# A change to a kernel

A Trainium2 kernel in raw Bass. Each change is traced through the code before it is run; then its result is given, and at the end why.

## The inputs

The reference program's inputs, by name, type and shape:

~~~text
L0_attn_hidden_states: float32 [4, 512, 512]
L0_attn_attention_mask: int32 [2, 1024]
L0_attn_ln_g: float32 [512]
L0_attn_ln_b: float32 [512]
L0_attn_Wq: float32 [512, 512]
L0_attn_bq: float32 [512]
L0_attn_Wqa: float32 [512, 512]
L0_attn_bqa: float32 [512]
L0_attn_Wk: float32 [512, 512]
L0_attn_bk: float32 [512]
L0_attn_Wka: float32 [512, 512]
L0_attn_bka: float32 [512]
L0_attn_Wv: float32 [512, 512]
L0_attn_bv: float32 [512]
L0_ffn_gate_w: int32 [2048, 512]
L0_ffn_gate_scale: float32 [2048]
L0_ffn_up_w: int32 [2048, 512]
L0_ffn_up_scale: float32 [2048]
L0_ffn_down_w: int32 [512, 2048]
L0_ffn_down_scale: float32 [512]
L1_attn_Wq: float32 [512, 2048]
L1_attn_Wk: float32 [512, 2048]
L1_attn_Wv: float32 [512, 2048]
L1_attn_Wz: float32 [512, 2048]
L1_attn_Wa: float32 [512, 16]
L1_attn_Wb: float32 [512, 16]
L1_attn_conv_q_w: float32 [2048, 4]
L1_attn_conv_k_w: float32 [2048, 4]
L1_attn_conv_v_w: float32 [2048, 4]
L1_attn_norm_w: float32 [2048]
L1_attn_Wout: float32 [2048, 512]
L1_ffn_Wg: float32 [8, 512, 512]
L1_ffn_Wu: float32 [8, 512, 512]
L1_ffn_Wd: float32 [8, 512, 512]
L1_ffn_Wr: float32 [512, 8]
L1_ffn_temperature: float32 [1]
~~~

## The kernel

This version passes the check below. Parts that the changes do not touch are left out, as marked.

~~~python
import math
from contextlib import ExitStack, contextmanager
import numpy as np
import concourse.bass as bass
from concourse import mybir
F32 = mybir.dt.float32
F32R = mybir.dt.float32r
I32 = mybir.dt.int32
ALU = mybir.AluOpType
ACT = mybir.ActivationFunctionType
AX = mybir.AxisListType
P = 128
BATCH, SEQ, HID = 4, 512, 512
TOK = BATCH * SEQ
KC = HID // P
NTT = TOK // P
TPB = SEQ // P
# ... lines 18 to 27 left out
def product(pe, out, left, right, first=True, last=True):
    n = len(left)
    for k in range(n):
# ... lines 31 to 33 left out
        done = pe.matmul(out, ll, rh, start=False, stop=last and k == n - 1)
# ... lines 35 to 44 left out
def wait_apart(eng, sem, value):
    eng.wait_ge(sem, value)
    if not isinstance(value, int):
        eng.nop(nofuse=True)
class Chain:
    def __init__(self, eng, sem, base=0, apart=False):
        self.eng, self.sem, self.n, self.base, self.apart = eng, sem, 0, base, apart
    def link(self, ins):
        ins.then_inc(self.sem, 1)
        self.n += 1
        (wait_apart if self.apart else type(self.eng).wait_ge)(self.eng, self.sem, self.base + self.n)
# ... lines 56 to 59 left out
class Norm(Part):
    def __init__(self, nc, ctx, name, mem, rows=None, banks=None, normalise=True, rms=None, store=None):
        sem = Sems(nc, name)
        self.mem, self.normalise, self.turn, self.rms, self.store = mem, normalise, banks is not None, rms, store
# ... lines 64 to 68 left out
        if rms:
# ... lines 70 to 72 left out
            self.s_root = sem("root")
            self.s_res = sem("res")
# ... lines 75 to 81 left out
        self.s_turn = sem("turn")
# ... lines 83 to 87 left out
    def load(self, sp, g):
        for t in range(TPB):
            sp.dma_start(self.res[t], self.saved[:, bass.ds((g * TPB + t) * HID, HID)]).then_inc(self.s_res, 16)
# ... lines 91 to 93 left out
    def sync(self, sp):
# ... lines 95 to 98 left out
        if self.store is not None:
# ... lines 100 to 104 left out
            sp.wait_ge(self.s_store, 16 * BATCH)
    def statistics(self, dve, g):
        if self.rms:
            wait_apart(dve, self.s_res, (g + 1) * (16 * TPB))
            for t in range(TPB):
                dve.scalar_tensor_tensor(self.row(g, t), self.row(g, t), self.ms[:, bass.ds(g * TPB + t, 1)],
                                         self.res[t], op0=ALU.mult, op1=ALU.add).then_inc(self.s_sum, 1)
# ... lines 112 to 118 left out
        dve.tensor_scalar(self.std[:, :], self.mv[:, :, 1], LN_EPS, None, ALU.add).then_inc(self.s_var, 1)
# ... lines 120 to 127 left out
    def vector(self, dve):
        dve.sem_inc(self.s_lo, TPB)
        if self.rms:
            dve.tensor_reduce(self.ms[:, :], self.ssum.rearrange("p (j h) -> p j h", h=HEADS), AX.X,
                              ALU.add).then_inc(self.s_ms, 1)
            dve.wait_ge(self.s_ms, 1)
            dve.tensor_scalar(self.ms[:, :], self.ms[:, :], 1.0 / (HEADS * HDIM), RMS_EPS,
                              ALU.mult, ALU.add).then_inc(self.s_ms, 1)
# ... lines 136 to 146 left out
        with dve.Fori(0, BATCH - 1) as g:
# ... lines 148 to 156 left out
        for t in range(TPB):
            remainder(BATCH - 1, t)
# ... lines 159 to 163 left out
    def root(self, pool, g):
        wait_apart(pool, self.s_var, g + 1)
        pool.tensor_tensor(self.rstd[:, :], self.std[:, :], self.mem["minus_half"][:, 0:TPB],
                           ALU.pow).then_inc(self.s_std, 1)
    def gpsimd(self, pool):
# ... lines 169 to 172 left out
        if self.normalise:
            with pool.Fori(0, BATCH) as g:
                self.root(pool, g)
    def scalar(self, act):
        if self.turn:
            with act.Fori(0, BATCH) as g:
# ... lines 179 to 184 left out
    def tensor(self, pe):
        if self.turn:
            with pe.Fori(0, BATCH) as g:
# ... lines 188 to 195 left out
def gated_units(nc, name, mem, w_gate, w_up, w_down, units, before, name_after, scales=None, expert_weight=None,
                store=None):
    x_tok, xT_hi, xT_lo = mem["x_tok"], mem["xT_hi"], mem["xT_lo"]
    quantised = scales is not None
    with phase(nc) as ctx:
        sem = Sems(nc, name)
        def sb(what, shape, dt=F32):
            return ctx.enter_context(nc.sbuf_tensor(f"{name}_{what}", shape, dt))
        def bank(what):
            return ctx.enter_context(nc.psum_tensor(f"{name}_{what}", [P, 512], F32))
# ... lines 206 to 220 left out
        G = [bank(f"G{r}") for r in range(2)]
        U = [bank(f"U{r}") for r in range(2)]
        D = [bank(f"D{r}") for r in range(TPB)]
# ... lines 224 to 232 left out
        s_hhi = sem("hhi")
        s_hlo = sem("hlo")
# ... lines 235 to 241 left out
        after = Norm(nc, ctx, name_after, mem, store=store)
        NB = 2
        CH = FPU * BATCH
        def rotated(eng, before, body):
            before()
            with eng.Fori(0, units // 2 - 1) as i:
                body(i, False)
            body(units // 2 - 1, True)
        def weight_split_hi(act, pair, u, p):
            for m in range(3):
                if quantised:
                    act.wait_ge(s_deq, u * 3 + (m + 1))
                elif m == 0:
                    act.wait_ge(s_raw[p], pair * 48 + 48)
                act.activation(w_hi[p][m][:, :], flat[p][m], ACT.Copy).then_inc(s_whi, 1)
        with nc.Block() as block:
            @block.sync
            def _(sp):
                if quantised:
                    for t, src in ((scale_gate, scales[0]), (scale_up, scales[1]), (scale_down, scales[2])):
                        sp.dma_start(t[:, :], src).then_inc(s_const, 16)
                def load(u, p):
                    for m, w in enumerate((w_gate, w_up, w_down)):
                        src = w[u, :, :] if isinstance(u, int) else w[bass.ds(u, 1), :, :].rearrange("a p n -> (a p) n")
                        sp.dma_start(raw[p][m][:, :], src).then_inc(s_raw[p], 16)
# ... lines 267 to 273 left out
                with sp.Fori(1, units // 2) as i:
# ... lines 275 to 279 left out
            def _(pe):
                for part in ahead:
                    part.tensor(pe)
                pe.sem_inc(s_ahead, 1)
                pe.sem_inc(s_d, 2 * TPB)
                def gate_up(u, t, p):
# ... lines 286 to 288 left out
                    for f in range(FPU):
# ... lines 290 to 292 left out
                        for m, (out, done) in enumerate(((G, s_g), (U, s_u))):
# ... lines 294 to 296 left out
                            product(pe, out[f][:, :], left, right).then_inc(done, 1)
                def down(u, t, p):
                    s = u * BATCH + t
                    pe.wait_ge(s_hlo, s * FPU + 2 + FPU)
                    for tt in range(TPB):
                        pe.wait_ge(s_acc, s * TPB + (tt + 1))
                        at = slice(tt * P, (tt + 1) * P)
                        left = [(in_hi[t % 2][:, f, at], in_lo[t % 2][:, f, at]) for f in range(FPU)]
# ... lines 305 to 307 left out
                def body(i, last):
                    steps = [(2 * i + p, t, p) for p in range(2) for t in range(BATCH)]
                    for n, step in enumerate(steps):
# ... lines 311 to 314 left out
                        down(*step)
                rotated(pe, lambda: gate_up(0, 0, 0), body)
            @block.scalar
            def _(act):
# ... lines 319 to 326 left out
                def step(u, t, p):
                    for f in range(FPU):
                        r = u * CH + (t * FPU + f)
                        act.wait_ge(s_g, r + 1)
                        wait_apart(act, s_h, r + 1)
                        if quantised:
                            sc = scale_gate[:, bass.ds(u * FPU + f, 1)]
                            act.activation(gated[f][:, :], G[f][:, :], ACT.Silu, scale=sc).then_inc(s_silu, 1)
                        else:
                            act.activation(gated[f][:, :], G[f][:, :], ACT.Silu).then_inc(s_silu, 1)
                        act.wait_ge(s_h, r + 3)
                        act.wait_ge(s_d, (u * BATCH + t) * TPB + TPB)
                        act.activation(in_hi[t % 2][:, f, :], inner[f][:, :], ACT.Copy).then_inc(s_hhi, 1)
                def body(i, last):
                    for p in range(2):
                        for t in range(BATCH):
                            step(2 * i + p, t, p)
                            if t == 1 and not (last and p):
                                act.wait_ge(s_d, (2 * i + p) * (BATCH * TPB) + 2 * TPB)
# ... lines 346 to 348 left out
            def _(pool):
                pool.sem_inc(s_hlo, 2)
# ... lines 351 to 358 left out
                def body(i, last):
                    for p in range(2):
                        for t in range(BATCH):
                            for f in range(FPU):
                                r = (2 * i + p) * CH + (t * FPU + f)
                                pool.wait_ge(s_hhi, r + 1)
                                pool.tensor_tensor(in_lo[t % 2][:, f, :], inner[f][:, :],
                                                   f32(in_hi[t % 2][:, f, :]), ALU.subtract).then_inc(s_hlo, 1)
                            if t == 1 and not (last and p):
                                weight_split_lo(2 * i + p + 1, 1 - p)
                            if last and p and t:
                                after.root(pool, t - 1)
                    if last:
                        after.root(pool, BATCH - 1)
                rotated(pool, lambda: None, body)
            @block.vector
            def _(dve):
                dve.sem_inc(s_h, NB)
                dve.sem_inc(s_acc, TPB)
                def dequantise(pair, p):
                    dve.wait_ge(s_raw[p], pair * 48 + 48)
# ... lines 380 to 382 left out
                    for f in range(FPU):
                        last = dve.scalar_tensor_tensor(flat[p][2][:, f * HID:(f + 1) * HID],
                                                        raw[p][2][:, f * HID:(f + 1) * HID], 128.0,
                                                        scale_down[:, :], op0=ALU.subtract, op1=ALU.mult)
                    last.then_inc(s_deq, 1)
                def inner_chunks(u, t, p):
                    for f in range(FPU):
# ... lines 390 to 392 left out
                        dve.wait_ge(s_hlo, r + 1)
                        if quantised:
                            ins = dve.scalar_tensor_tensor(inner[f][:, :], U[f][:, :],
                                                           scale_up[:, bass.ds(u * FPU + f, 1)], gated[f][:, :],
                                                           op0=ALU.mult, op1=ALU.mult)
                        else:
                            ins = dve.tensor_tensor(inner[f][:, :], U[f][:, :], gated[f][:, :], ALU.mult)
                        ins.then_inc(s_h, 1)
                def add(u, t, p, e):
                    for tt in range(TPB):
                        s = (u * BATCH + t) * TPB + tt
# ... lines 404 to 407 left out
                        if expert_weight is None:
                            ins = dve.tensor_tensor(row, D[tt][:, :], row, ALU.add)
                        else:
                            ins = dve.scalar_tensor_tensor(row, D[tt][:, :],
                                                           expert_weight[:, bass.ds(e + j * EXPERTS, 1)], row,
                                                           op0=ALU.mult, op1=ALU.add)
# ... lines 414 to 419 left out
                def rows_done(u, t):
                    dve.wait_ge(s_acc, (u * BATCH + t) * TPB + 2 * TPB)
                    after.rows_done(dve, t)
                def body(i, last):
                    steps = [(2 * i + p, t, p) for p in range(2) for t in range(BATCH)]
                    for n, (u, t, p) in enumerate(steps):
# ... lines 426 to 433 left out
                        add(u, t, p, i)
                    if last:
                        rows_done(u, BATCH - 1)
                rotated(dve, lambda: inner_chunks(0, 0, 0), body)
def until(eng, sem, value):
    if not isinstance(value, int) or value > 0:
        eng.wait_ge(sem, value)
def pooled_attention(nc, mem, x, w, biases):
    x_tok, ident = mem["x_tok"], mem["ident"]
    NAMES = ("q", "qa", "k", "ka", "v")
    SCALE = 1.0 / math.sqrt(HID)
    with phase(nc) as ctx:
        sem = Sems(nc, "pool")
        def sb(what, shape, dt=F32):
            return ctx.enter_context(nc.sbuf_tensor(f"pool_{what}", shape, dt))
        w_hi = {n: sb(f"w{n}_hi", [P, KC, HID], F32R) for n in NAMES}
        w_lo = {n: sb(f"w{n}_lo", [P, KC, HID], F32R) for n in NAMES}
        h_hi, h_lo = sb("h_hi", [P, KC, SEQ], F32R), sb("h_lo", [P, KC, SEQ], F32R)
        m_hi, m_lo = sb("m_hi", [P, KC, SEQ], F32R), sb("m_lo", [P, KC, SEQ], F32R)
        xn = sb("xn", [P, TPB, HID])
        hf = [sb(f"hf{j}", [P, SEQ]) for j in range(2)]
# ... lines 455 to 461 stand in the diff
        stats, mv = sb("stats", [P, TPB, 6]), sb("mv", [P, TPB, 2])
        var, rstd = sb("var", [P, TPB]), sb("rstd", [P, TPB])
        stats2, mv2 = sb("stats2", [P, TPB, 6]), sb("mv2", [P, TPB, 2])
        var2, rstd2 = sb("var2", [P, TPB]), sb("rstd2", [P, TPB])
        banks = [ctx.enter_context(nc.psum_tensor(f"pool_bank{j}", [P, SEQ], F32)) for j in range(4)]
        turned = [ctx.enter_context(nc.psum_tensor(f"pool_turned{j}", [P, TPB, P], F32)) for j in range(2)]
        back = [ctx.enter_context(nc.psum_tensor(f"pool_back{j}", [P, HID], F32)) for j in range(2)]
        G_, B_, BQ, BQA, BK, BKA, BV = (lambda k, n=n: col[:, n * KC + k:n * KC + k + 1] for n in range(7))
        staging = {"q": qf, "k": kf, "qa": mixed, "v": vf, "ka": res}
        ORDER = ("q", "k", "qa", "v", "ka")
# ... lines 472 to 478 left out
        s_ones = sem("ones")
        s_n1 = sem("n1")
        s_r1 = sem("r1")
        s_t = sem("t")
        s_hf = sem("hf")
        s_hhi, s_hlo = sem("hhi"), sem("hlo")
        s_mm = sem("mm")
# ... lines 486 to 511 stand in the diff
                view = x_tok[:, :].rearrange("p (j n) -> p j n", n=HID)
                def row(b):
                    sp.dma_start(view[:, b * TPB:(b + 1) * TPB, :],
                                 x[b, :, :].rearrange("(j p) n -> p j n", p=P)).then_inc(s_x, 16)
                    sp.wait_ge(s_x, (b + 1) * 16)
# ... lines 517 to 523 left out
                for b in range(1, BATCH):
                    row(b)
            @block.tensor
            def _(pe):
                def weights_ready(n):
                    at = ORDER.index(n)
                    pe.wait_ge(s_wlo_p if at % 2 else s_wlo_d, at // 2 + 1)
                def chunks(kind, b, rh, rl):
                    for m in range(KC):
                        at = place(kind, b, m)
                        until(pe, s_ev, at - 3)
                        product(pe, banks[m][:, :],
                                [(w_hi[kind][:, k, m * P:(m + 1) * P], w_lo[kind][:, k, m * P:(m + 1) * P])
                                 for k in range(KC)],
                                [(rh[:, k, :], rl[:, k, :]) for k in range(KC)]).then_inc(s_mm, 1)
                def turn(b):
                    pe.wait_ge(s_n1, b * N1 + N1)
                    for k in range(KC):
                        until(pe, s_hf, b * KC + (k - 1))
# ... lines 543 to 583 stand in the diff
                for n, c in ((0, 3), (1, 5)):
                    act.activation(scaled[:, n * KC:(n + 1) * KC], col[:, c * KC:(c + 1) * KC], ACT.Copy,
                                   scale=SCALE).then_inc(s_scaled, 1)
                act.wait_ge(s_scaled, 2)
                def split_hi(n):
                    act.wait_ge(s_raw[n], 16)
                    act.activation(w_hi[n][:, :, :], staging[n][:, :, :], ACT.Copy).then_inc(s_whi, 1)
                def bank(kind, b, m):
                    act.wait_ge(s_mm, place(kind, b, m) + 1)
                    return banks[m][:, :]
                def turn(b, first=False):
                    for k in range(KC):
                        act.wait_ge(s_t, b * KC + (k + 1))
                        until(act, s_hlo, b * KC + (k - 1))
                        act.activation(hf[k % 2][:, :], turned[k % 2][:, :, :].rearrange("p a b -> p (a b)"),
                                       ACT.Identity, bias=B_(k), scale=G_(k)).then_inc(s_hf, 1)
                        act.wait_ge(s_hf, b * KC + (k + 1))
# ... lines 601 to 652 stand in the diff
                def weight_lo(at):
                    n = ORDER[at]
                    pool.wait_ge(s_whi, at + 1)
                    pool.tensor_tensor(w_lo[n][:, :, :], staging[n][:, :, :], f32(w_hi[n][:, :, :]),
                                       ALU.subtract).then_inc(s_wlo_p, 1)
                def split_lo(hi_sem, lo_sem, hi, lo, src, b):
                    for m in range(KC):
                        pool.wait_ge(hi_sem, b * KC + (m + 1))
                        pool.tensor_tensor(lo[:, m, :], src(m), f32(hi[:, m, :]), ALU.subtract).then_inc(lo_sem, 1)
# ... lines 662 to 688 stand in the diff
                        x_tok[:, bass.ds(b * (TPB * HID) + t * HID, HID)]
                def weight_lo(at):
                    n = ORDER[at]
                    dve.wait_ge(s_whi, at + 1)
                    dve.tensor_tensor(w_lo[n][:, :, :], staging[n][:, :, :], f32(w_hi[n][:, :, :]),
                                      ALU.subtract).then_inc(s_wlo_d, 1)
                def first_norm(b, first=False):
                    wait_apart(dve, s_x, b * 16 + 16)
                    at = b * N1
                    for t in range(TPB):
                        dve.bn_stats(stats[:, t, :], row(b, t)).then_inc(s_n1, 1)
                    for t in range(TPB):
                        wait_apart(dve, s_n1, at + (t + 1))
                        dve.bn_aggr(mv[:, t, :], stats[:, t, :]).then_inc(s_n1, 1)
                    for t in range(TPB):
                        dve.wait_ge(s_n1, at + (TPB + t + 1))
                        dve.tensor_scalar(var[:, t:t + 1], mv[:, t, 1:2], LN_EPS, None, ALU.add).then_inc(s_n1, 1)
                    dve.wait_ge(s_r1, b + 1)
                    if not first:
                        dve.wait_ge(s_t, b * KC)
# ... lines 709 to 733 stand in the diff
                        dve.wait_ge(s_b, b * TPB + (t + 1))
                        dve.tensor_tensor(row(b, t), row(b, t), back[t % 2][:, :], ALU.add).then_inc(s_add, 1)
                        wait_apart(dve, s_add, b * TPB + (t + 3))
                        dve.bn_stats(stats2[:, t, :], row(b, t)).then_inc(s_n2, 1)
                    for t in range(TPB):
                        wait_apart(dve, s_n2, at + (t + 1))
                        dve.bn_aggr(mv2[:, t, :], stats2[:, t, :]).then_inc(s_n2, 1)
                    for t in range(TPB):
                        dve.wait_ge(s_n2, at + (TPB + t + 1))
                        dve.tensor_scalar(var2[:, t:t + 1], mv2[:, t, 1:2], LN_EPS, None, ALU.add).then_inc(s_n2, 1)
                    dve.wait_ge(s_r2, b + 1)
                    for t in range(TPB):
                        dve.tensor_scalar(row(b, t), row(b, t), mv2[:, t, 0:1], rstd2[:, t:t + 1],
                                          ALU.subtract, ALU.mult).then_inc(s_n2, 1)
                def prologue():
                    dve.memset(ones[:, :], 1.0).then_inc(s_ones, 1)
                    dve.wait_ge(s_ones, 1)
# ... lines 751 to 766 stand in the diff
        self.mem, self.w, self.n, self.n_tok = mem, w, n, n_tok
        self.by_token, self.by_feature = by_token, by_feature
        (self.w_hi, self.w_lo), (self.w_f, self.rows) = parts, plain
        self.prod, self.turned = banks
        self.s_w, self.s_hi, self.s_lo = sem("w"), sem("hi"), sem("lo")
        self.s_p = sem("p")
# ... lines 773 to 775 left out
        self.s_out = sem("out")
# ... lines 777 to 784 left out
    def sync(self, sp):
        if self.by_feature is not None:
            with sp.Fori(0, BATCH) as b:
                wait_apart(sp, self.s_r, b + 1)
                sp.dma_start(self.by_feature[:, bass.ds(b * SEQ, SEQ)], self.rows[0:self.n, :]).then_inc(self.s_out, 16)
            sp.wait_ge(self.s_out, 16 * BATCH)
    def vector(self, dve):
        n = self.n_tok
        with dve.Fori(0, BATCH) as b:
# ... lines 794 to 796 left out
        dve.wait_ge(self.s_c, BATCH)
        if self.by_feature is not None:
            dve.wait_ge(self.s_out, 16 * BATCH)
    def scalar(self, act):
        for b in range(BATCH):
            act.wait_ge(self.s_p, b + 1)
            if b:
                act.wait_ge(self.s_t, b)
                if self.by_feature is not None:
                    act.wait_ge(self.s_out, 16 * b)
            act.activation(self.rows, self.prod, ACT.Copy).then_inc(self.s_r, 1)
    def tensor(self, pe):
        xT_hi, xT_lo = self.mem["xT_hi"], self.mem["xT_lo"]
        pe.wait_ge(self.s_lo, 1)
        for b in range(BATCH):
# ... lines 812 to 823 left out
        pe.wait_ge(self.s_c, BATCH)
def lagged_attention(nc, mem, w_heads, w_out, conv, norm_w, tables, band, lag_a, lag_b, saved, before):
# ... lines 826 to 828 left out
    STEPS = HEADS * BATCH
    CONV = LAGS
    SPLIT_AT = {1: (0, 1), 2: (2, 3), 3: (4,)}
    with phase(nc) as ctx:
        sem = Sems(nc, "lag")
        def sb(what, shape, dt=F32):
            return ctx.enter_context(nc.sbuf_tensor(f"lag_{what}", shape, dt))
        def bank(what, shape=(P, SEQ)):
            return ctx.enter_context(nc.psum_tensor(f"lag_{what}", list(shape), F32))
# ... lines 838 to 860 left out
        ones = sb("ones", [P, 1])
        ssum = mem["ssum"]
        A, B = bank("A"), bank("B")
        scores = bank("scores", (P, TPB, 256))
        NORM_AT = 160
        VT, O = bank("VT"), bank("O")
        OP = [bank(f"OP{j}") for j in range(2)]
# ... lines 868 to 884 left out
        s_n2 = sem("n2")
        s_rn = sem("rn")
        s_b = sem("b")
        s_gate = sem("gate")
        s_p1 = sem("p1")
        s_p2 = sem("p2")
# ... lines 891 to 896 left out
        def slots(eng, task):
            def slot(i, c):
                steps = []
                for lag in range(4):
                    ok = not isinstance(i, int) or 0 <= 8 * i + c - lag < STEPS
                    steps.append(Step(i, c - lag) if ok else None)
                task(*steps)
            for c in range(3):
                slot(0, c)
            with eng.Fori(0, STEPS // 8 - 1) as i:
                for c in range(3, 11):
                    slot(i, c)
            for c in range(3, 11):
                slot(STEPS // 8 - 1, c)
        class Step:
            def __init__(self, i, c):
                if not isinstance(i, int):
                    self.s, self.head = i * 8 + c, i * 2 + c // BATCH
                else:
                    self.s, self.head = 8 * i + c, 2 * i + c // BATCH
                self.b, self.buf, self.wbuf = c % BATCH, c % 2, (c // BATCH) % 2
                self.known = isinstance(i, int)
            def past(self, eng, sem_, per=1, back=1):
                until(eng, sem_, (self.s - (back - 1)) * per)
            def past_apart(self, eng, sem_):
                self.past(eng, sem_)
                if not self.known:
                    eng.nop(nofuse=True)
            def now(self, eng, sem_, per=1, part=None):
                eng.wait_ge(sem_, self.s * per + (per if part is None else part))
        def next_head(st):
            return not st.known or st.head + 1 < HEADS
        def at(t, col):
            return t[:, bass.ds(col, 1)]
        with nc.Block() as block:
            @block.sync
            def _(sp):
                def load(head):
                    one = slice(head, head + 1) if isinstance(head, int) else bass.ds(head, 1)
# ... lines 936 to 941 left out
                for t, src in ((cos_sin[:, :, :].rearrange("p a n -> p (a n)"), tables), (band_t[:, :], band),
                               (conv_t[:, :], conv), (norm_t[:, :], norm_w)):
                    sp.dma_start(t, src).then_inc(s_const, 16)
# ... lines 945 to 947 left out
                def task(f, l1, l2, l3):
                    if f:
# ... lines 950 to 954 left out
                        src = lag_b[slice(row, row + 1) if isinstance(row, int) else bass.ds(row, 1),
                                    f.b * SEQ:(f.b + 1) * SEQ]
                        sp.dma_start(b_row[:, 0:SEQ], src.to_broadcast([P, SEQ])).then_inc(s_b, 16)
# ... lines 958 to 967 left out
            def _(pe):
                def projection(st, n, out, done):
                    cols = slice(st.b * SEQ, (st.b + 1) * SEQ)
                    product(pe, out[:, :],
                            [(w_hi[st.wbuf][:, n, k, :], w_lo[st.wbuf][:, n, k, :]) for k in range(KC)],
                            [(xT_hi[:, k, cols], xT_lo[:, k, cols]) for k in range(KC)]).then_inc(done, 1)
# ... lines 974 to 979 left out
                def task(f, l1, l2, l3):
# ... lines 981 to 988 left out
                    if l2:
                        l2.now(pe, s_p2)
# ... lines 991 to 1021 left out
                    if l1:
                        l1.now(pe, s_sqr, 2)
                        l1.past(pe, s_p1)
                        for n in range(2):
                            for t in range(TPB):
                                col = NORM_AT + n * TPB + t
                                pe.matmul(scores[:, 0, col:col + 1], squares[:, n, t * P:(t + 1) * P], ones[:, :],
# ... lines 1029 to 1047 left out
            def _(act):
                def split_hi(head, buf, mats):
                    act.wait_ge(s_raw, head * 32 + 32)
                    for n in mats:
                        if n < 4:
                            act.activation(w_hi[buf][:, n, :, :], raw[:, n, :, :], ACT.Copy).then_inc(s_whi, 1)
                        else:
                            act.activation(wo_hi[buf][:, :], raw_out[:, :], ACT.Copy).then_inc(s_whi, 1)
# ... lines 1056 to 1058 left out
                split_hi(0, 0, range(5))
# ... lines 1060 to 1062 left out
                def task(f, l1, l2, l3):
                    if f:
                        for n, (done, src, out) in enumerate(((s_q, A, s_sq), (s_k, B, s_sk))):
                            f.now(act, done)
                            f.past(act, s_cqk, 8, 2)
                            act.activation(act_in[n][f.buf][:, PAD:], src[:, :], ACT.Silu).then_inc(out, 1)
# ... lines 1069 to 1080 left out
                    if l1:
                        l1.now(act, s_b, 16)
                        l1.past_apart(act, s_p1)
                        for t in range(TPB):
                            tok = l1.b * TPB + t
                            last = act.activation(gate[:, t, :], b_row[:, t * P:t * P + BAND], ACT.Tanh,
                                                  scale=at(lag_a, l1.head + tok * HEADS))
# ... lines 1088 to 1125 left out
            def _(pool):
                def split_lo(head, buf, mats):
                    for n in mats:
                        pool.wait_ge(s_whi, head * 5 + (n + 1))
                        if n < 4:
                            pool.tensor_tensor(w_lo[buf][:, n, :, :], raw[:, n, :, :], f32(w_hi[buf][:, n, :, :]),
                                               ALU.subtract).then_inc(s_wlo, 1)
                        else:
                            pool.tensor_tensor(wo_lo[buf][:, :], raw_out[:, :], f32(wo_hi[buf][:, :]),
                                               ALU.subtract).then_inc(s_wlo, 1)
# ... lines 1136 to 1139 left out
                def task(f, l1, l2, l3):
                    if f:
                        f.past(pool, s_s, 1, 2)
                        for n, (c, out) in enumerate(((cq, rot_q[f.buf][:, 0:SEQ]), (ck, rot_k[f.buf][:, :]))):
                            f.now(pool, s_cqk, 8, 7 + n)
                            pool.tensor_tensor(out, c[:, :], cos_sin[:, 0, :], ALU.mult).then_inc(s_cos, 1)
# ... lines 1146 to 1148 left out
                    if l1:
# ... lines 1150 to 1153 left out
                        pool.tensor_tensor(prob[:, :, :], prob[:, :, :],
                                           band_t[:, :].unsqueeze(1).to_broadcast([P, TPB, BAND]),
                                           ALU.mult).then_inc(s_p2, 1)
# ... lines 1157 to 1163 left out
            def _(dve):
                for part in ahead:
                    part.vector(dve)
                dve.sem_inc(s_acc, 2)
# ... lines 1168 to 1173 left out
                dve.memset(ones[:, :], 1.0).then_inc(s_init, 1)
                dve.tensor_scalar(lag_a, lag_a, 0.5, None, ALU.mult).then_inc(s_init, 1)
# ... lines 1176 to 1182 left out
                def task(f, l1, l2, l3):
# ... lines 1184 to 1202 left out
                    if l2:
                        l2.now(dve, s_ot)
                        l2.now(dve, s_sz)
                        dve.scalar_tensor_tensor(y[:, :], O[:, :], at(norm_t, l2.head), y[:, :],
                                                 op0=ALU.mult, op1=ALU.mult).then_inc(s_y, 1)
                    if l3:
                        for t in range(TPB):
# ... lines 1210 to 1212 left out
                            dve.tensor_tensor(row, OP[t % 2][:, :], row, ALU.add).then_inc(s_acc, 1)
                    if f:
                        for n, (rot, sw) in enumerate(((rot_q[f.buf][:, 0:SEQ], swapped[0]),
                                                       (rot_k[f.buf][:, :], swapped[1]))):
                            f.now(dve, s_swap[n], 32)
                            dve.tensor_tensor(sw[:, :], sw[:, :], cos_sin[:, 1, :], ALU.mult).then_inc(s_rot, 1)
                        for n, (rot, sw) in enumerate(((rot_q[f.buf][:, 0:SEQ], swapped[0]),
# ... lines 1220 to 1222 left out
                            dve.tensor_tensor(rot, rot, sw[:, :], ALU.add).then_inc(s_rot, 1)
                    if l1:
                        l1.now(dve, s_s)
                        l1.past(dve, s_rn)
                        dve.tensor_scalar(norm2[:, :], scores[:, 0, NORM_AT:NORM_AT + 2 * TPB], 1e-24, None,
                                          ALU.max).then_inc(s_n2, 1)
                        l1.now(dve, s_gate)
                        l1.past(dve, s_o)
                        dve.scalar_tensor_tensor(prob[:, :, :], gate[:, :, :], 1.0, scores[:, :, 0:BAND],
                                                 op0=ALU.add, op1=ALU.mult).then_inc(s_p1, 1)
# ... lines 1233 to 1235 left out
class Route(Part):
    CENTER, LOWER, UPPER = 1.0 / math.e, 0.5 - math.log(4.0 / 3.0), 0.5
    def __init__(self, nc, ctx, logits, temperature, number):
        sem = Sems(nc, "route")
# ... lines 1240 to 1244 left out
        self.key, self.picked, self.both, self.left = (tile(n) for n in ("key", "picked", "both", "left"))
        self.best, self.total, self.none, self.some = (small(n, [P, NTT]) for n in ("best", "total", "none", "some"))
        self.num, self.temp, self.inv_t = small("num", [P, EXPERTS]), small("temp", [P, 1]), small("inv_t", [P, 1])
        self.s_in, self.s_own, self.s_t = sem("in"), sem("own"), sem("t")
# ... lines 1249 to 1251 left out
    def early(self, sp):
        sp.dma_start(self.num, self.number).then_inc(self.s_in, 16)
        sp.dma_start(self.temp, self.temperature.rearrange("(a n) -> a n", a=1).to_broadcast([P, 1])).then_inc(self.s_in, 16)
# ... lines 1255 to 1262 left out
    def vector(self, dve):
        inh, dist, zone, wz, fb, out = self.inh, self.dist, self.zone, self.wz, self.fb, self.out
        key, picked, both, left = self.key, self.picked, self.both, self.left
# ... lines 1266 to 1269 left out
        dve.reciprocal(self.inv_t, self.temp).then_inc(self.s_t, 1)
        step = Chain(dve, self.s_own).link
# ... lines 1272 to 1274 left out
        step(dve.scalar_tensor_tensor(zone, inh, UPPER, zone, op0=ALU.is_le, op1=ALU.mult))
# ... lines 1276 to 1306 left out
def program(nc, a, out):
    lag_b = nc.dram_tensor("lag_b_scratch", [2 * HEADS, TOK], F32, kind="Internal").ap()
# ... lines 1309 to 1347 left out
def kernel(**inputs):
# ... lines 1349 to 1404 left out
    result = run_bass_kernel_spmd(nc, [host], core_ids=[0])
    return result.results[0]["out"].reshape(BATCH, SEQ, HID)
~~~

## The check

Each version is built for the chip and then run in the instruction-level simulator with its race detector on. The run must end, and the outputs must be finite and agree with the reference within bounds. A version can fail by a data race, a semaphore race, a deadlock, NaN or inf, wrong values, a read of memory that it has not written, or a refusal by the build. The simulator fills memory that was never written with NaN and refuses most reads of bytes that still belong to an earlier tile.

## Change 1, to the kernel above

~~~diff
--- before.py
+++ after.py
@@ -455,7 +455,7 @@
         qf, kf, vf = sb("qf", [P, KC, SEQ]), sb("kf", [P, KC, SEQ]), sb("vf", [P, KC, SEQ])
         mixed, res = sb("mixed", [P, KC, SEQ]), sb("res", [P, KC, SEQ])
         expw = [sb(f"expw{j}", [P, SEQ]) for j in range(KC)]
-        cum = sb("cum", [P, SEQ])
+        cum = [sb(f"cum{j}", [P, SEQ]) for j in range(2)]
         ones = sb("ones", [P, 1])
         col = sb("col", [P, 7 * KC])
         scaled = sb("scaled", [P, 2 * KC])
@@ -486,26 +486,34 @@
         s_ev = sem("ev")
         s_qhi, s_qlo = sem("qhi"), sem("qlo")
         s_mhi, s_mlo = sem("mhi"), sem("mlo")
-        s_p1 = sem("p1")
-        s_p2 = sem("p2")
+        s_step = {k: sem(f"step_{k}") for k in ("qa", "ka")}
+        s_gain = {k: sem(f"gain_{k}") for k in ("qa", "ka")}
+        s_out = {k: sem(f"out_{k}") for k in ("qa", "ka")}
         s_b = sem("b")
         s_add = sem("add")
         s_n2 = sem("n2")
         s_r2 = sem("r2")
         N1 = 4 * TPB
         N2 = 4 * TPB
-        ROW = 6 * KC
+        ROW = 4 * KC
         FRONT, SLOT = 3 * KC, 5 * KC
         def place(kind, b, m):
-            if kind in ("v", "ka"):
-                return FRONT + b * SLOT + ("v", "ka").index(kind) * KC + m
-            n = ("q", "k", "qa").index(kind) * KC + m
-            return n if isinstance(b, int) and b == 0 else FRONT + (b - 1) * SLOT + 2 * KC + n
+            if isinstance(b, int) and b == 0 and kind in ("q", "k", "qa"):
+                return ("q", "k", "qa").index(kind) * KC + m
+            if isinstance(b, int) and b == BATCH - 1 and kind == "ka":
+                return FRONT + b * SLOT + KC + m
+            own = b if kind in ("v", "ka") else b - 1
+            return FRONT + own * SLOT + ("v", "q", "ka", "k", "qa").index(kind) * KC + m
+        def step(b, m, n):
+            return b * ROW + (m // 2 * 8 + n * 2 + m % 2)
         def in_slots(eng, prologue, slot):
             prologue()
-            with eng.Fori(0, BATCH - 1) as i:
+            slot(0, 1)
+            with eng.Fori(1, BATCH - 1) as i:
                 slot(i, i + 1)
             slot(BATCH - 1, None)
+        def later(b):
+            return not isinstance(b, int) or b > 0
         with nc.Block() as block:
             @block.sync
             def _(sp):
@@ -543,41 +551,44 @@
                         for t in range(TPB):
                             last = pe.transpose(turned[k % 2][:, t, :], xn[:, t, k * P:(k + 1) * P], ident[:, :])
                         last.then_inc(s_t, 1)
-                def queries_and_keys(b, first=False):
-                    if first:
-                        weights_ready("q")
+                def queries(b):
                     pe.wait_ge(s_hlo, b * KC + KC)
                     chunks("q", b, h_hi, h_lo)
-                    if first:
-                        weights_ready("k")
-                    chunks("k", b, h_hi, h_lo)
                 def query_weights(b):
                     pe.wait_ge(s_qlo, b * KC + KC)
                     chunks("qa", b, m_hi, m_lo)
                 def prologue():
                     turn(0)
-                    queries_and_keys(0, True)
+                    weights_ready("q")
+                    queries(0)
+                    weights_ready("k")
+                    chunks("k", 0, h_hi, h_lo)
                     weights_ready("qa")
                     query_weights(0)
                     weights_ready("v")
                     weights_ready("ka")
-                def slot(b, nxt):
-                    chunks("v", b, h_hi, h_lo)
-                    pe.wait_ge(s_mlo, b * KC + KC)
-                    chunks("ka", b, m_hi, m_lo)
-                    if nxt is not None:
-                        turn(nxt)
-                        queries_and_keys(nxt)
-                    pe.wait_ge(s_p2, b * ROW + (ROW + 1))
+                def turn_back(b):
+                    pe.wait_ge(s_out["ka"], b * KC + KC)
                     for t in range(TPB):
                         pe.wait_ge(s_add, b * TPB + (t + 1))
                         for m in range(KC):
                             last = pe.transpose(back[t % 2][:, m * P:(m + 1) * P], res[:, m, t * P:(t + 1) * P],
                                                 ident[:, :])
                         last.then_inc(s_b, 1)
+                def slot(b, nxt):
+                    chunks("v", b, h_hi, h_lo)
+                    if later(b):
+                        turn_back(b - 1)
                     if nxt is not None:
+                        turn(nxt)
+                        queries(nxt)
+                    pe.wait_ge(s_mlo, b * KC + KC)
+                    chunks("ka", b, m_hi, m_lo)
+                    if nxt is not None:
+                        chunks("k", nxt, h_hi, h_lo)
                         query_weights(nxt)
                 in_slots(pe, prologue, slot)
+                turn_back(BATCH - 1)
             @block.scalar
             def _(act):
                 act.wait_ge(s_col, 16)
@@ -601,52 +612,59 @@
                         if not first:
                             act.wait_ge(s_mm, place("v", b - 1, KC - 1) + 1)
                         act.activation(h_hi[:, k, :], hf[k % 2][:, :], ACT.Copy).then_inc(s_hhi, 1)
-                def queries_and_keys(b, first=False):
+                def queries(b):
                     for m in range(KC):
                         src = bank("q", b, m)
-                        if not first:
-                            act.wait_ge(s_p1, b * ROW)
+                        until(act, s_gain["qa"], b * KC)
                         act.activation(qf[:, m, :], src, ACT.Identity, bias=BQ(m)).then_inc(s_ev, 1)
+                def split_queries(b):
+                    for m in range(KC):
                         act.wait_ge(s_ev, place("q", b, m) + 1)
-                        if not first:
+                        if later(b):
                             act.wait_ge(s_mm, place("ka", b - 1, KC - 1) + 1)
                         act.activation(m_hi[:, m, :], qf[:, m, :], ACT.Copy).then_inc(s_qhi, 1)
-                    if first:
-                        split_hi("qa")
-                        split_hi("v")
+                def keys(b):
                     for m in range(KC):
-                        act.activation(kf[:, m, :], bank("k", b, m), ACT.Identity, bias=BK(m)).then_inc(s_ev, 1)
-                def exponentials(kind, b, column, free_sem, free_value):
+                        src = bank("k", b, m)
+                        until(act, s_out["qa"], b * KC)
+                        act.activation(kf[:, m, :], src, ACT.Identity, bias=BK(m)).then_inc(s_ev, 1)
+                def exponentials(kind, b, column, other, rows_of_other):
                     for m in range(KC):
                         src = bank(kind, b, m)
-                        if free_sem is not None:
-                            act.wait_ge(free_sem, free_value)
+                        if later(rows_of_other):
+                            act.wait_ge(s_out[other], (rows_of_other - 1) * KC + (m + 1))
                         act.activation(expw[m][:, :], src, ACT.Exp, bias=scaled[:, column + m:column + m + 1],
                                        scale=SCALE).then_inc(s_ev, 1)
                 def split_mixed(b):
                     for m in range(KC):
-                        act.wait_ge(s_p1, b * ROW + (m + 1) * 6)
+                        act.wait_ge(s_out["qa"], b * KC + (m + 1))
                         act.wait_ge(s_mm, place("qa", b, KC - 1) + 1)
                         act.activation(m_hi[:, m, :], mixed[:, m, :], ACT.Copy).then_inc(s_mhi, 1)
                 def prologue():
                     split_hi("q")
                     split_hi("k")
                     turn(0, True)
-                    queries_and_keys(0, True)
-                    exponentials("qa", 0, 0, None, 0)
+                    queries(0)
+                    split_queries(0)
+                    split_hi("qa")
+                    keys(0)
+                    split_hi("v")
+                    exponentials("qa", 0, 0, "ka", 0)
                     split_hi("ka")
-                    split_mixed(0)
                 def slot(b, nxt):
                     for m in range(KC):
                         src = bank("v", b, m)
-                        act.wait_ge(s_p2, b * ROW + 1)
+                        until(act, s_out["ka"], b * KC)
                         act.activation(vf[:, m, :], src, ACT.Identity, bias=BV(m)).then_inc(s_ev, 1)
-                    exponentials("ka", b, KC, s_p1, b * ROW + ROW)
                     if nxt is not None:
                         turn(nxt)
-                        queries_and_keys(nxt)
-                        exponentials("qa", nxt, 0, s_p2, b * ROW + (ROW + 1))
-                        split_mixed(nxt)
+                        queries(nxt)
+                    split_mixed(b)
+                    exponentials("ka", b, KC, "qa", b + 1)
+                    if nxt is not None:
+                        split_queries(nxt)
+                        keys(nxt)
+                        exponentials("qa", nxt, 0, "ka", nxt)
                 in_slots(act, prologue, slot)
             @block.gpsimd
             def _(pool):
@@ -662,27 +680,46 @@
                 def root(b, steps, n, src, out, done):
                     pool.wait_ge(steps, b * n + 3 * TPB)
                     pool.tensor_tensor(out[:, :], src[:, :], mem["minus_half"][:, 0:TPB], ALU.pow).then_inc(done, 1)
-                def front_lo(b):
+                def split_h(b):
                     split_lo(s_hhi, s_hlo, h_hi, h_lo, lambda m: hf[m % 2][:, :], b)
-                    split_lo(s_qhi, s_qlo, m_hi, m_lo, lambda m: qf[:, m, :], b)
+                def gain(kind, b, pair, by):
+                    for m in (2 * pair, 2 * pair + 1):
+                        pool.wait_ge(s_step[kind], step(b, m, 0) + 1)
+                        pool.tensor_tensor(expw[m][:, :], expw[m][:, :], by[:, m, :],
+                                           ALU.mult).then_inc(s_gain[kind], 1)
+                def result(kind, b, pair, by, out):
+                    for m in (2 * pair, 2 * pair + 1):
+                        pool.wait_ge(s_step[kind], step(b, m, 3) + 1)
+                        pool.tensor_tensor(out[:, m, :], expw[m][:, :], by[:, m, :], ALU.mult).then_inc(s_out[kind], 1)
                 def prologue():
                     root(0, s_n1, N1, var, rstd, s_r1)
-                    split_lo(s_hhi, s_hlo, h_hi, h_lo, lambda m: hf[m % 2][:, :], 0)
+                    split_h(0)
                     weight_lo(1)
                     split_lo(s_qhi, s_qlo, m_hi, m_lo, lambda m: qf[:, m, :], 0)
                     weight_lo(3)
-                    split_lo(s_mhi, s_mlo, m_hi, m_lo, lambda m: mixed[:, m, :], 0)
                 def slot(b, nxt):
                     if nxt is not None:
                         root(nxt, s_n1, N1, var, rstd, s_r1)
-                        front_lo(nxt)
-                    root(b, s_n2, N2, var2, rstd2, s_r2)
+                    gain("qa", b, 0, qf)
                     if nxt is not None:
-                        split_lo(s_mhi, s_mlo, m_hi, m_lo, lambda m: mixed[:, m, :], nxt)
+                        split_h(nxt)
+                    result("qa", b, 0, kf, mixed)
+                    gain("qa", b, 1, qf)
+                    result("qa", b, 1, kf, mixed)
+                    split_lo(s_mhi, s_mlo, m_hi, m_lo, lambda m: mixed[:, m, :], b)
+                    if later(b):
+                        root(b - 1, s_n2, N2, var2, rstd2, s_r2)
+                    gain("ka", b, 0, mixed)
+                    if nxt is not None:
+                        split_lo(s_qhi, s_qlo, m_hi, m_lo, lambda m: qf[:, m, :], nxt)
+                    until(pool, s_b, b * TPB)
+                    result("ka", b, 0, vf, res)
+                    gain("ka", b, 1, mixed)
+                    result("ka", b, 1, vf, res)
                 in_slots(pool, prologue, slot)
+                root(BATCH - 1, s_n2, N2, var2, rstd2, s_r2)
             @block.vector
             def _(dve):
-                dve.sem_inc(s_p2, 1)
                 dve.sem_inc(s_add, 2)
                 def row(b, t):
                     return x_tok[:, (b * TPB + t) * HID:(b * TPB + t + 1) * HID] if isinstance(b, int) else \
@@ -709,25 +746,26 @@
                     for t in range(TPB):
                         dve.tensor_scalar(xn[:, t, :], row(b, t), mv[:, t, 0:1], rstd[:, t:t + 1],
                                           ALU.subtract, ALU.mult).then_inc(s_n1, 1)
-                def pooling(kind, b, m, sem_, at, gain, by, out):
-                    chain = Chain(dve, sem_, at)
-                    dve.wait_ge(s_ev, place(kind, b, m) + 1)
-                    e = expw[m]
-                    chain.link(dve.tensor_tensor_scan(cum[:, :], ones[:, :].to_broadcast([P, SEQ]), e[:, :], 0.0, ALU.mult, ALU.add))
-                    chain.link(dve.reciprocal(cum[:, :], cum[:, :]))
-                    chain.link(dve.tensor_tensor(e[:, :], e[:, :], cum[:, :], ALU.mult))
-                    chain.link(dve.tensor_tensor(e[:, :], e[:, :], gain, ALU.mult))
-                    chain.link(dve.tensor_tensor_scan(cum[:, :], ones[:, :].to_broadcast([P, SEQ]), e[:, :], 0.0, ALU.mult, ALU.add))
-                    chain.link(dve.tensor_tensor(out, cum[:, :], by, ALU.mult))
-                def first_pooling(b, first=False):
-                    if not first:
-                        dve.wait_ge(s_mlo, b * KC)
-                    for m in range(KC):
-                        pooling("qa", b, m, s_p1, b * ROW + 6 * m, qf[:, m, :], kf[:, m, :], mixed[:, m, :])
-                def second_pooling(b):
-                    dve.wait_ge(s_add, b * TPB + 2)
-                    for m in range(KC):
-                        pooling("ka", b, m, s_p2, b * ROW + (6 * m + 1), mixed[:, m, :], vf[:, m, :], res[:, m, :])
+                def pooling(kind, b):
+                    every = ones[:, :].to_broadcast([P, SEQ])
+                    done = s_step[kind]
+                    def own(m, n):
+                        dve.wait_ge(done, step(b, m, n) + 1)
+                    for pair in range(KC // 2):
+                        both = [(2 * pair + j, expw[2 * pair + j][:, :], cum[j][:, :]) for j in range(2)]
+                        for m, e, c in both:
+                            dve.wait_ge(s_ev, place(kind, b, m) + 1)
+                            dve.tensor_tensor_scan(c, every, e, 0.0, ALU.mult, ALU.add).then_inc(done, 1)
+                        for m, e, c in both:
+                            own(m, 0)
+                            dve.reciprocal(c, c).then_inc(done, 1)
+                        for m, e, c in both:
+                            own(m, 1)
+                            dve.wait_ge(s_gain[kind], b * KC + (m + 1))
+                            dve.tensor_tensor(c, e, c, ALU.mult).then_inc(done, 1)
+                        for m, e, c in both:
+                            own(m, 2)
+                            dve.tensor_tensor_scan(e, every, c, 0.0, ALU.mult, ALU.add).then_inc(done, 1)
                 def second_norm(b):
                     at = b * N2
                     for t in range(TPB):
@@ -751,16 +789,17 @@
                     weight_lo(0)
                     first_norm(0, True)
                     weight_lo(2)
-                    first_pooling(0, True)
-                    weight_lo(4)
                 def slot(b, nxt):
                     if nxt is not None:
                         first_norm(nxt)
-                    second_pooling(b)
-                    second_norm(b)
-                    if nxt is not None:
-                        first_pooling(nxt)
+                    pooling("qa", b)
+                    if later(b):
+                        second_norm(b - 1)
+                    else:
+                        weight_lo(4)
+                    pooling("ka", b)
                 in_slots(dve, prologue, slot)
+                second_norm(BATCH - 1)
 class Projection(Part):
     def __init__(self, nc, ctx, name, mem, w, n, by_token, n_tok, parts, plain, banks, by_feature=None):
         sem = Sems(nc, name)
~~~

### Trace

1. The diff, hunk by hunk.
 - `cum` becomes two tiles of [P, SEQ] fp32, 2 KiB more per partition.
 - `s_p1`/`s_p2` are replaced by `s_step`, `s_gain`, `s_out`, each keyed "qa" and "ka". `ROW` becomes 4*KC = 16. `place` is renumbered and `step`, `later` are added. `in_slots` peels slot(0, 1).
 - PE: `queries` and `turn_back` are split off. The slot order becomes v(b), turn_back(b-1), turn(nxt), q(nxt), ka(b), k(nxt), qa(nxt). The prologue keeps `weights_ready("ka")`.
 - ACT: queries, split, keys, exponentials and split_mixed are reordered with new waits.
 - Pool: `gain` and `result` take over multiplies on `expw`, `mixed`, `res`. `split_h(nxt)` stands between gain pair 0 and result pair 0.
 - DVE: `sem_inc(s_p2, 1)` goes and `pooling` runs in pairs. `weight_lo(4)` moves from the prologue to slot(0) after `pooling("qa", b)`. `second_norm` lags one batch.

2. Numbering of `place`. FRONT = 12, SLOT = 20.
 - Prologue: q 0-3, k 4-7, qa 8-11.
 - Slot 0: v 12-15, q(1) 16-19, ka(0) 20-23, k(1) 24-27, qa(1) 28-31. Slot 1 starts with v at 32.
 - Slot 3: v 72-75, ka 76-79 by the special case.
 - PE issues in this order, and ACT evicts q, k, qa, then v, q, ka, k, qa. `until(pe, s_ev, at - 3)` waits for the eviction of the same bank's previous content, number at-4. This closes.

3. Numbering of `step`. For b=0: m=0,1 give n=0 → 0,1; n=1 → 2,3; n=2 → 4,5; n=3 → 6,7. Pair 1 gives 8-15, and b=1 starts at 16. DVE increments in exactly that order. This closes.

4. Does `expw` get overwritten early? `gain` waits `step(b, m, 0) + 1`, so the first scan has read e. DVE's third operation waits `s_gain[kind], b * KC + (m + 1)`. The last scan writes e after `own(m, 2)`, and `result` waits for step 3. ACT's exponentials ka(b) wait `s_out["qa"]` at b*4+m+1, and qa(nxt) waits `s_out["ka"]` at (nxt-1)*4+m+1. This closes. The new Pool operands `expw`, `qf`, `kf`, `mixed`, `vf`, `res` are all SBUF, so Pool may touch them.

5. The other reused buffers.
 - `qf`: queries(nxt) wait `s_gain["qa"]` ≥ nxt*4. The low split of q(b) precedes that gain in data order through `s_qlo`, PE, `s_mm`, ACT and DVE.
 - `kf`: keys(nxt) wait `s_out["qa"]` ≥ nxt*4.
 - `m_hi`: split_mixed waits for the qa(b) matmuls, split_queries for ka(b-1).
 - `vf`: waits `s_out["ka"]` ≥ b*4.
 - `res`: Pool waits `s_b` ≥ b*TPB before result ka(b), which covers turn_back(b-1).
 No data fault appears here. `cum[0]` is rewritten by pair 1 after the same engine's scan of pair 0 read it. The Trainium skill says VectorE's queue is strict FIFO and that a held successor starts after the pipe empties. It gives no explicit statement on the detector for write-after-read, so this stays a small open point.

6. The prologue, engine by engine. Can PE leave it?
 - q: `weights_ready("q")` has at=0 and needs `s_wlo_d` ≥ 1, given by DVE `weight_lo(0)`.
 - k: at=1 needs `s_wlo_p` ≥ 1, given by Pool `weight_lo(1)`.
 - qa: at=2 needs `s_wlo_d` ≥ 2, given by DVE `weight_lo(2)` after ACT's third `split_hi`, which stands before `keys(0)`. Matmuls qa(0) run once `s_qlo` ≥ 4.
 - v: at=3 needs `s_wlo_p` ≥ 2, given by Pool `weight_lo(3)`, with `s_whi` ≥ 4 from `split_hi("v")`. Reached.
 - ka: at=4 needs `s_wlo_d` ≥ 4//2+1 = 3. The third increment comes from `weight_lo(4)`, now in DVE's slot(0) behind `pooling("qa", 0)`.

7. Can DVE finish `pooling("qa", 0)` while PE waits there?
 - `first_norm(1)` needs `s_t` ≥ 4 (turn(0) gave 4) and `s_r1` ≥ 2, from Pool's `root(1)`, whose input `s_n1` ≥ 16+12 DVE supplies first. It passes.
 - Pair 0: exponentials qa(0) are evicted in ACT's prologue. Scans 0 and 1 raise `s_step["qa"]`, and Pool's `gain("qa", 0, 0, qf)` gives `s_gain` = 2. The pair finishes and `s_step["qa"]` = 8.
 - Pair 1: scans and reciprocals run, then `dve.wait_ge(s_gain[kind], b * KC + (m + 1))` with m=2 needs 3. That comes from Pool's `gain("qa", b, 1, qf)`.

8. Where is Pool then? Slot(0, 1): root(1), gain pair 0, then `split_h(nxt)` with nxt=1. Its first wait is `pool.wait_ge(hi_sem, b * KC + (m + 1))`, that is `s_hhi` ≥ 5. turn(0) gave 4. The fifth comes from ACT's turn(1).
 - ACT slot(0): first `bank("v", 0, 0)` waits `s_mm` ≥ 13, and PE has issued only 12 chunk groups. Even past it, turn(1) waits `s_t` ≥ 5.
 - PE issues v(0) and turn(1) only after `weights_ready("ka")`.
 The circle is: PE waits `s_wlo_d` ≥ 3 (DVE `weight_lo(4)`); DVE waits `s_gain["qa"]` ≥ 3 (Pool gain pair 1); Pool waits `s_hhi` ≥ 5 (ACT turn(1)); ACT waits `s_mm` ≥ 13 (PE). None of these semaphores has another supplier in the printed lines.

9. Is that the only circle? Slot 1 has another. PE's turn_back(0) at t=2 needs `s_add` ≥ 3, while `sem_inc(s_add, 2)` gives 2. The third comes from second_norm(0), behind `pooling("qa", 1)` on DVE. That needs `s_gain["qa"]` ≥ 7, and Pool reaches this gain only after `split_h(2)`, which needs `s_hhi` ≥ 9 from turn(2). PE issues turn(2) after turn_back(0). The placement of `split_h` before gain pair 1 thus closes a second circle, independent of the first.

10. Weighing. The numbering and buffer hand-overs hold. The four-engine wait circle in slot 0 depends on no timing, since each queue issues its waits in program order. It is met before the `cum` reuse of pair 1's second user matters and before any output of this phase. The forecast is a hang in slot 0, with the slot 1 circle behind it.

Verdict before the run: it deadlocks (chance of passing: 2 in 100).

### Result

The version was refused by the build.

~~~text
AssertionError: ran out of SBUF while allocating tensor pool_cum1 (dt.float32[128, 512]); need 2048B, have 1312B (base=228032, top=229344)
  line 1443, in kernel: program(nc, dram, out)
  line 1362, in program: pooled_attention(nc, mem, a["x"], {n: a["w_" + n] for n in ("q", "qa", "k", "ka", "v")}, a["columns"])
  line 458, in pooled_attention: cum = [sb(f"cum{j}", [P, SEQ]) for j in range(2)]
  line 448, in sb: return ctx.enter_context(nc.sbuf_tensor(f"pool_{what}", shape, dt))
~~~

## Trying a fix

`pool_cum1` needs 512 * 4 = 2048 B, but 229344 - 228032 = 1312 B remain. The second tile of the new `cum` line overflows, with `ones`, `col` and the statistics still to come. A repair can give each pair two scratch rows in existing space. Row m of the pooling's output fits: DVE's last scan has read it before Pool's `result` writes it. Before `pooling("qa", b)`, `mixed` has been used up by DVE's wait on `s_gain["ka"]`; before `pooling("ka", b)`, the `s_b` waits of `second_norm(b - 1)` release `res`. Some other buffers would need new waits. The circles of steps 8 and 9 stand behind the refusal, so PE's wait for the ka weights moves to their use, and `turn(nxt)` goes before `turn_back(b - 1)`.

~~~diff
--- before.py
+++ after.py
@@ -456,5 +456,4 @@
         mixed, res = sb("mixed", [P, KC, SEQ]), sb("res", [P, KC, SEQ])
         expw = [sb(f"expw{j}", [P, SEQ]) for j in range(KC)]
-        cum = [sb(f"cum{j}", [P, SEQ]) for j in range(2)]
         ones = sb("ones", [P, 1])
         col = sb("col", [P, 7 * KC])
@@ -567,5 +566,4 @@
                     query_weights(0)
                     weights_ready("v")
-                    weights_ready("ka")
                 def turn_back(b):
                     pe.wait_ge(s_out["ka"], b * KC + KC)
@@ -578,9 +576,12 @@
                 def slot(b, nxt):
                     chunks("v", b, h_hi, h_lo)
+                    if nxt is not None:
+                        turn(nxt)
                     if later(b):
                         turn_back(b - 1)
                     if nxt is not None:
-                        turn(nxt)
                         queries(nxt)
+                    if not later(b):
+                        weights_ready("ka")
                     pe.wait_ge(s_mlo, b * KC + KC)
                     chunks("ka", b, m_hi, m_lo)
@@ -750,8 +751,9 @@
                     every = ones[:, :].to_broadcast([P, SEQ])
                     done = s_step[kind]
+                    out = {"qa": mixed, "ka": res}[kind]
                     def own(m, n):
                         dve.wait_ge(done, step(b, m, n) + 1)
                     for pair in range(KC // 2):
-                        both = [(2 * pair + j, expw[2 * pair + j][:, :], cum[j][:, :]) for j in range(2)]
+                        both = [(m, expw[m][:, :], out[:, m, :]) for m in (2 * pair, 2 * pair + 1)]
                         for m, e, c in both:
                             dve.wait_ge(s_ev, place(kind, b, m) + 1)
~~~

Both `cum` tiles go, so the phase needs 2048 B less than the passing kernel. Staged weights in `mixed` and `res` are read before the first scan, through PE, ACT and `s_ev`. PE now issues `turn(nxt)` first, which feeds ACT, `split_h(nxt)`, gain pair 1 and DVE's additions; `turn_back(b - 1)` needs no `root`. The risk is a missed ordering on the reused rows or another circle among the four queues; tracing every slot showed neither. Chance of passing: 84 in 100.

The patched version passed the check.

The patch cures the fault for the check: the phase now fits and the run ends with the right values. The patched version was not run on a chip. The pairs stay; the dedicated `cum` tiles go, and `turn_back(b - 1)` now follows `turn(nxt)`. No run tested the two moves on PE alone, so neither circle is proven. For the first, `weight_lo(4)` in DVE's prologue would also do, since ACT's prologue reaches `split_hi("ka")`.

## Why change 1 failed

The deciding rule comes from the message: each tile must fit between the base, where the next tile would start, and the top that it prints. Before the change the single `cum` was the last 2 KiB tile of the phase, and only small tiles such as `ones`, `col`, `scaled` and the statistics followed it, which the remaining space could hold. Storage that the phase already owns needs no further bytes, but its earlier readers must be finished.

On a chip. The build refuses this version, so no program exists and nothing reaches a chip.

The trace in hindsight. Step 1 wrote "2 KiB more per partition", and no later step added up the space. It was assumed that a second 2 KiB tile fits. A lower bound could be formed. The printed tiles up to the first `cum` tile make 178176 bytes per partition, and the slices of `x_tok` imply 16 × 512 × 4 = 32768 more, giving 210944. A second `cum` brings it to 212992, which is 208 KiB, about what the Trainium skill's SBUF page calls usable, with `ident`, `ones`, `col`, `scaled` and the statistics tiles still to be counted.

Step 10 put the hang first, but allocation comes before any wait is run. The circles of steps 8 and 9 recount correctly from the printed lines, though no run showed them. The patched version opens both: PE waits for the ka weights only after `turn(1)` and `queries(1)` are issued, and `turn(nxt)` stands before `turn_back(b - 1)`.

Step 5 left the reuse of `cum[0]` open. `own(0, 2)` waits for the last operation that writes it, but the last scan's read is followed by pair 1 with no wait on step 3. No run tested that, and the patched version has no such reuse, since each m has its own row. Step 10 says that the circle is met before this reuse matters, which is false by step 7: pair 1's scans and reciprocals, which rewrite both `cum` tiles, stand before the wait on `s_gain`.

To carry over. When a change adds or enlarges a tile in a phase that already holds many full-size tiles, add up the phase and the persistent tiles against the roughly 208 KiB usable on trn2 before tracing any semaphore.
